# A change to a kernel

A Trainium2 kernel in raw Bass. Each change is traced through the code before it is run; then its result is given, and at the end why.

## The inputs

From the reference program:

~~~python
kernel_name = 'mk_xattn_seq_d2_seqx_r8_3dee25'
~~~

The reference program's inputs, by name, type and shape:

~~~text
x: float32 [2, 512, 128]
ctx_1024: float32 [2, 77, 128]
L0_xattn_ln1_g: float32 [128]
L0_xattn_ln1_b: float32 [128]
L0_xattn_ln2_g: float32 [128]
L0_xattn_ln2_b: float32 [128]
L0_xattn_ln3_g: float32 [128]
L0_xattn_ln3_b: float32 [128]
L0_xattn_a1_wq: float32 [128, 128]
L0_xattn_a1_wk: float32 [128, 128]
L0_xattn_a1_wv: float32 [128, 128]
L0_xattn_a1_wo: float32 [128, 128]
L0_xattn_a1_bo: float32 [128]
L0_xattn_a2_wq: float32 [128, 128]
L0_xattn_a2_wk: float32 [128, 128]
L0_xattn_a2_wv: float32 [128, 128]
L0_xattn_a2_wo: float32 [128, 128]
L0_xattn_a2_bo: float32 [128]
L0_xattn_ff_w1: float32 [128, 1024]
L0_xattn_ff_b1: float32 [1024]
L0_xattn_ff_w2: float32 [512, 128]
L0_xattn_ff_b2: float32 [128]
L0_xattn_d_q1: float32 [1]
L0_xattn_d_k1: float32 [1]
L0_xattn_d_v1: float32 [1]
L0_xattn_d_w1: float32 [1]
L0_xattn_d_q2: float32 [1]
L0_xattn_d_k2: float32 [1]
L0_xattn_d_v2: float32 [1]
L0_xattn_d_w2: float32 [1]
L1_xattn_W_qkv: float32 [128, 384]
L1_xattn_W_self_out: float32 [128, 128]
L1_xattn_W_q: float32 [128, 128]
L1_xattn_W_kv: float32 [128, 256]
L1_xattn_W_cross_out: float32 [128, 128]
L1_xattn_W1: float32 [128, 512]
L1_xattn_b1: float32 [512]
L1_xattn_W2: float32 [512, 128]
L1_xattn_b2: float32 [128]
L1_xattn_ln1_scale: float32 [128]
L1_xattn_ln1_bias: float32 [128]
L1_xattn_ln2_scale: float32 [128]
L1_xattn_ln2_bias: float32 [128]
L1_xattn_ln3_scale: float32 [128]
L1_xattn_ln3_bias: float32 [128]
~~~

## The kernel

This version passes the check below. Parts that the changes do not touch are left out, as marked.

~~~python
import struct
from contextlib import ExitStack
import concourse.bass as bass
from concourse import mybir
F32 = mybir.dt.float32
BF16 = mybir.dt.bfloat16
FP16 = mybir.dt.float16
ALU = mybir.AluOpType
ACT = mybir.ActivationFunctionType
AX = mybir.AxisListType
P = 128
B, N, M = 2, 512, 77
H, DH = 16, 8
NB = N // P
F1 = 1024
F2 = 512
NC = F2 // P
VE = DH + 1
SCALE = float(DH) ** -0.5
EPS0, EPS1 = 1e-5, 1e-6
RND = 1.5 * 2.0 ** 23
H16 = 1024.0
TOP = 255.0
TOP2 = struct.unpack("<f", struct.pack("<HH", 0x437F, 0x437F))[0]
HV = 8
BIG = 1.0e30
PARTS = 3
STACKS = 5
DATA = PARTS * PARTS * DH
ROWS = DATA + PARTS
assert ROWS <= P
G4 = 4
ONES2 = struct.unpack("<f", struct.pack("<HH", 0x3F80, 0x3F80))[0]
# ... lines 34 to 43 stand in the diff
GH = 4
LN_NAMES = ["L0_xattn_ln1_g", "L0_xattn_ln1_b", "L0_xattn_ln2_g", "L0_xattn_ln2_b", "L0_xattn_ln3_g", "L0_xattn_ln3_b",
            "L1_xattn_ln1_scale", "L1_xattn_ln1_bias", "L1_xattn_ln2_scale", "L1_xattn_ln2_bias",
            "L1_xattn_ln3_scale", "L1_xattn_ln3_bias"]
VROWS = len(LN_NAMES) + F1 // P + F2 // P
COL_B1_0 = len(LN_NAMES)
COL_B1_1 = COL_B1_0 + F1 // P
SCALARS = ["L0_xattn_d_q1", "L0_xattn_d_k1", "L0_xattn_d_v1", "L0_xattn_d_w1",
           "L0_xattn_d_q2", "L0_xattn_d_k2", "L0_xattn_d_v2", "L0_xattn_d_w2"]
SQUARE = ["L0_xattn_a1_wq", "L0_xattn_a1_wk", "L0_xattn_a1_wv", "L0_xattn_a1_wo",
          "L0_xattn_a2_wq", "L0_xattn_a2_wk", "L0_xattn_a2_wv", "L0_xattn_a2_wo",
          "L1_xattn_W_self_out", "L1_xattn_W_q", "L1_xattn_W_cross_out"]
BIASES = ["L0_xattn_a1_bo", "L0_xattn_a2_bo", "L0_xattn_ff_b2", "L1_xattn_b2"]
def build(nc, ins, out):
    ctx = ExitStack()
    with ctx:
        def sb(name, shape, dt=F32):
            return ctx.enter_context(nc.sbuf_tensor(name, shape, dt))
        def sem(name):
            return ctx.enter_context(nc.semaphore(name))
        x = sb("x", [P, B * NB, P])
        xhat = sb("xhat", [P, B * NB, P])
        nT = sb("nT", [P, B * N])
        stats = sb("stats", [P, B * NB, 6])
        mv = sb("mv", [P, B * NB, 2])
        vareps = sb("vareps", [P, B * NB])
        rstd = sb("rstd", [P, B * NB])
        neghalf = sb("neghalf", [P, NB])
        ident = sb("ident", [P, P])
        ident16 = sb("ident16", [P, P], FP16)
        identb = sb("identb", [P, P], BF16)
        mask_qk = sb("mask_qk", [P, P], BF16)
        mask_kq = sb("mask_kq", [P, P], BF16)
        headmask = sb("headmask", [P, H])
        headmask4 = sb("headmask4", [P, G4])
        ones_k = sb("ones_k", [PARTS, N], BF16)
        ones_row = sb("ones_row", [1, P])
        scal_row = sb("scal_row", [1, 8])
        scal = sb("scal", [P, 8])
        rscal = sb("rscal", [P, 8])
        lgs = sb("lgs", [P, 2])
        ods = sb("ods", [P, 2])
        vrows = sb("vrows", [VROWS, P])
        cols = sb("cols", [P, VROWS])
        wsq = {n: sb("w_" + n, [P, P]) for n in SQUARE}
        wqkv = sb("wqkv", [P, 3 * P])
        wkv = sb("wkv", [P, 2 * P])
        bias_bc = {n: sb("bc_" + n, [P, P]) for n in BIASES}
        ffw1 = sb("ffw1", [P, F1])
        ffw2 = sb("ffw2", [P, NC, P])
        w1 = sb("w1", [P, F2])
        w2 = sb("w2", [P, NC, P])
        ctx_tok = sb("ctx_tok", [M, B, P])
        ctxT = sb("ctxT", [P, B * M])
        qt = sb("qt", [P, N])
        qt2 = sb("qt2", [P, N])
        qi = sb("qi", [P, B * N], BF16)
        vi = sb("vi", [P, B * NB * P], BF16)
        q_st = sb("q_st", [P, B * H * N], BF16)
        k_st = sb("k_st", [P, B * H * N], BF16)
        k_z = k_st[:].rearrange("p (b t g n) -> p b t g n", b=B, t=G4, g=G4)
        q4 = q_st[:, 0:B * G4 * N].rearrange("p (b t n) -> p b t n", b=B, t=G4)
        kparts = q_st[:, B * G4 * N:B * (G4 + PARTS) * N].rearrange("p (b t n) -> p b t n", b=B, t=PARTS)
        zeros = sb("zeros", [P, N], BF16)
        groupmask = sb("groupmask", [P, G4])
        place_q = sb("place_q", [32, P], BF16)
# ... lines 110 to 144 left out
        k1m = arena[:, 3 * N:7 * N].rearrange("p (g n) -> p g n", g=G4)
        qraw = [arena[:, 7 * N:8 * N], qt[:]]
# ... lines 147 to 151 left out
        nmp = sb("nmp", [P, NB, PARTS, H], BF16)
        nmT = sb("nmT", [PARTS * H, N], BF16)
        pt1 = arena[:].rearrange("p (r g n) -> p r g n", r=2, g=GH)
        gact = sb("gact", [P, 2, N])
        gg = arena[:, GH * HW:GH * HW + NC * B * N].rearrange("p (c n) -> p c n", c=NC)
        ps = ctx.enter_context(nc.psum_tensor("ps", [P, 8, N], F32))
        scr_i = nc.dram_tensor("scr_i", [B, 1 + PARTS, P, N], BF16, kind="Internal").ap()
        scr_q = nc.dram_tensor("scr_q", [B, PARTS + 1, P, N], BF16, kind="Internal").ap()
        scr_k = nc.dram_tensor("scr_k", [B, PARTS + 1, P, N], BF16, kind="Internal").ap()
        scr_m = nc.dram_tensor("scr_m", [B, PARTS * H, N], BF16, kind="Internal").ap()
        ld = {n: sem("ld_" + n) for n in ["x0", "x1", "ln1", "rows", "scal", "w_a1", "w_ctx", "w_a2", "wo", "ctx",
                                          "bias", "ff", "l1a", "l1b"]}
        k_ident, k_head, k_rest, k_ids = (sem("k_" + n) for n in ["ident", "head", "rest", "ids"])
        consts_dve = sem("consts_dve")
        cols_ps = sem("cols_ps")
        cols_all = sem("cols_all")
        ln_chain, ln_var, ln_rstd, ln_xhat, ln_T, ln_out = (sem("ln_" + n) for n in
                                                            ["chain", "var", "rstd", "xhat", "T", "out"])
        res_ready = sem("res_ready")
        proj_done = sem("proj_done")
        qchain, qclip, q_int = (sem(n) for n in ["qchain", "qclip", "q_int"])
        i_hi, i_r, i_mid, i_lo, i_place, i_ps, i_q0, i_k0, i_zeros = (sem("i_" + n) for n in
            ["hi", "r", "mid", "lo", "place", "ps", "q0", "k0", "zeros"])
        i_scr, i_stk, i_fill = ([sem(n + str(b)) for b in range(B)] for n in ["i_scr", "i_stk", "i_fill"])
        a_scores, a_max, a_exp, a_rec, a_scaled, a_quant, a_T, a_evac, a_pv = (sem("a_" + n) for n in
            ["scores", "max", "exp", "rec", "scaled", "quant", "T", "evac", "pv"])
        o_tok, o_T, o_Ts, o_wo = (sem("o_" + n) for n in ["tok", "T", "Ts", "wo"])
        c_ready, c_kv1, c_bd = (sem("c_" + n) for n in ["ready", "kv1", "bd"])
        bias_in = sem("bias_in")
        ctx_T = sem("ctx_T")
        ctx_Ts = sem("ctx_Ts")
        x_scores, x_max, x_sub, x_exp, x_chain, x_norm, x_16, x_T0, x_T1, x_pv = (sem("x_" + n) for n in
            ["scores", "max", "sub", "exp", "chain", "norm", "16", "T0", "T1", "pv"])
        x_evac0, x_evac1, c_top, c_neg = (sem(n) for n in ["x_evac0", "x_evac1", "c_top", "c_neg"])
        y_scores, y_max, y_sub, y_exp, y_T, y_evac, y_pv, y_ox, y_oT, y_rec, y_norm = (sem("y_" + n) for n in
            ["scores", "max", "sub", "exp", "T", "evac", "pv", "ox", "oT", "rec", "norm"])
        f_mm, f_act, f_mul, f_out, g_mm, g_act, g_out = (sem("f_" + n) for n in
            ["mm", "act", "mul", "out", "mm1", "act1", "out1"])
        s_hi, s_r, s_mid, s_lo, s_v, s_ones, y_q, s_raw, s_k1 = (sem("s_" + n) for n in
            ["hi", "r", "mid", "lo", "v", "ones", "yq", "raw", "k1"])
        k_ones = sem("k_ones")
        k_head4 = sem("k_head4")
        q_early, q_late, k_early, k_late = ([sem(n + str(b)) for b in range(B)]
                                            for n in ["q_early", "q_late", "k_early", "k_late"])
        s_stk = {n + str(b): sem("s_stk_" + n + str(b)) for n in "qk" for b in range(B)}
        m_scores, m_max, m_chain, m_parts, m_T, m_Ts, m_scr, m_row = (sem("m_" + n) for n in
            ["scores", "max", "chain", "parts", "T", "Ts", "scr", "row"])
        p_scores, p_exp, p_pv, p_ox, p_T, p_rec, p_norm = (sem("p_" + n) for n in
            ["scores", "exp", "pv", "ox", "T", "rec", "norm"])
        stored = sem("stored")
        block = ctx.enter_context(nc.Block())
        def tok(b):
            return slice(NB * b, NB * b + NB)
        def feat(b):
            return slice(N * b, N * b + N)
        def glue_banks(stage, b):
            if stage == 0 and b == 1:
                return 7, 7
            if stage == 1:
                return 6 + b, 6 + b
            if stage == 2 and b == 0:
                return 6, 6
            if stage == 4 and b == 1:
                return 7, 7
            return 4 * b, 4 * b + 1
# ... lines 217 to 223 stand in the diff
        def _(sp):
            xv = ins["x"].rearrange("b (n p) d -> p (b n) d", p=P)
            def row(n, r):
                return sp.dma_start(vrows[r:r + 1, :], ins[n].rearrange("(a n) -> a n", a=1))
            sp.dma_start(x[:, tok(0), :], xv[:, tok(0), :]).then_inc(ld["x0"], 16)
            for r in range(2):
                row(LN_NAMES[r], r).then_inc(ld["ln1"], 16)
            sp.dma_start(x[:, tok(1), :], xv[:, tok(1), :]).then_inc(ld["x1"], 16)
            for n in ["L0_xattn_a1_wq", "L0_xattn_a1_wk", "L0_xattn_a1_wv"]:
                sp.dma_start(wsq[n][:], ins[n]).then_inc(ld["w_a1"], 16)
            sp.dma_start(ctx_tok[:], ins["ctx_1024"].rearrange("b m d -> m b d")).then_inc(ld["ctx"], 16)
            for n in ["L0_xattn_a2_wk", "L0_xattn_a2_wv"]:
                sp.dma_start(wsq[n][:], ins[n]).then_inc(ld["w_ctx"], 16)
            sp.dma_start(wkv[:], ins["L1_xattn_W_kv"]).then_inc(ld["w_ctx"], 16)
            def fill(b):
                first = 1 - b
                n = G4 - first
                sp.dma_start(q4[:, b, first:, :], zeros[:].unsqueeze(1).to_broadcast([P, n, N])).then_inc(i_fill[b], 16)
                sp.dma_start(k_st[:, (b * G4 + first) * G4 * N:(b + 1) * H * N].rearrange("p (h n) -> p h n", n=N),
                             zeros[:].unsqueeze(1).to_broadcast([P, n * G4, N])).then_inc(i_fill[b], 16)
            sp.wait_ge(i_zeros, 1)
            fill(0)
            def place(b):
                first = 1 - b
                sp.wait_ge(q_int, [2, 5][b])
                sp.dma_start(scr_i[b, 0], qi[:, feat(b)]).then_inc(i_scr[b], 16)
                sp.wait_ge(i_lo, b + 1)
                sp.dma_start(scr_i[b, 1:].rearrange("t p n -> p t n"), kparts[:, b]).then_inc(i_scr[b], 16)
                sp.wait_ge(i_fill[b], 32)
                sp.wait_ge(i_scr[b], 32)
                for g in range(G4):
                    for p in range(PARTS):
                        at = 32 * g + DH * p
                        for dst, src in ((q4[at:at + DH, b, first:, :], 0), (k_z[at:at + DH, b, first:, g, :], 1 + p)):
                            sp.dma_start(dst,
                                         scr_i[b, src].rearrange("(t g d) n -> g d t n", t=G4, g=G4)[g, :, first:, :])\
                                .then_inc(i_stk[b], 16)
            place(0)
            for r in range(2, len(LN_NAMES)):
                row(LN_NAMES[r], r).then_inc(ld["rows"], 16)
            sp.dma_start(vrows[COL_B1_0:COL_B1_1, :], ins["L0_xattn_ff_b1"].rearrange("(a n) -> a n", n=P))\
                .then_inc(ld["rows"], 16)
            sp.dma_start(vrows[COL_B1_1:VROWS, :], ins["L1_xattn_b1"].rearrange("(a n) -> a n", n=P))\
                .then_inc(ld["rows"], 16)
            for n in BIASES:
                sp.dma_start(bias_bc[n][:], ins[n].partition_broadcast(P)).then_inc(ld["bias"], 16)
            for n in ["L0_xattn_a1_wo", "L0_xattn_a2_wo"]:
                sp.dma_start(wsq[n][:], ins[n]).then_inc(ld["wo"], 16)
            sp.dma_start(wsq["L0_xattn_a2_wq"][:], ins["L0_xattn_a2_wq"]).then_inc(ld["w_a2"], 16)
            sp.dma_start(ffw1[:], ins["L0_xattn_ff_w1"]).then_inc(ld["ff"], 16)
            sp.dma_start(ffw2[:], ins["L0_xattn_ff_w2"].rearrange("(c p) n -> p c n", p=P)).then_inc(ld["ff"], 16)
            sp.dma_start(wqkv[:], ins["L1_xattn_W_qkv"]).then_inc(ld["l1a"], 16)
            for n in ["L1_xattn_W_self_out", "L1_xattn_W_q", "L1_xattn_W_cross_out"]:
                sp.dma_start(wsq[n][:], ins[n]).then_inc(ld["l1a"], 16)
            sp.dma_start(w1[:], ins["L1_xattn_W1"]).then_inc(ld["l1b"], 16)
            sp.dma_start(w2[:], ins["L1_xattn_W2"].rearrange("(c p) n -> p c n", p=P)).then_inc(ld["l1b"], 16)
            fill(1)
            place(1)
            def by_head(t):
                return t.rearrange("(d h) n -> h d n", d=DH)
            def stack(dst, b, row, src):
                sem_ = s_stk[("q" if dst is q_st else "k") + str(b)]
                sp.dma_start(dst[row:row + src.shape[0] * DH, b * H * N:(b + 1) * H * N],
                             src.rearrange("t (d h) n -> (t d) (h n)", d=DH)).then_inc(sem_, 16)
            for b in range(B):
# ... lines 289 to 300 left out
                for at in (2, 3):
                    sp.dma_start(by_head(scr_k[b, at]), kp[b][:, 2, :]).then_inc(k_late[b], 16)
# ... lines 303 to 330 left out
        def _(pool):
# ... lines 332 to 374 left out
            def l1_constants():
                pool.memset(mask_qk[:], 0.0).then_inc(k_rest, 1)
                pool.memset(mask_kq[:], 0.0).then_inc(k_rest, 1)
                pool.wait_ge(k_rest, 3)
                pool.affine_select(out=mask_qk[:], in_=mask_qk[:], compare_op=ALU.is_ge, fill=-BIG, base=0,
# ... lines 380 to 422 left out
            def split(b):
                src = (qraw[b], kraw[b])
# ... lines 425 to 443 left out
        def _(act):
            for k, n in enumerate(SCALARS):
                act.dma_start(scal_row[0:1, k:k + 1], ins[n].rearrange("(a n) -> a n", a=1)).then_inc(ld["scal"], 16)
            def norm_out(g):
# ... lines 448 to 451 left out
                nc.scalar.activation(nT[:, feat(b)], ps[:, glue_banks(s, b)[0], :], ACT.Identity,
                                     bias=cols[:, 2 * s + 1:2 * s + 2], scale=cols[:, 2 * s:2 * s + 1])\
                    .then_inc(ln_out, 1)
            def out_T(g):
                b = g % B
                bank = glue_banks(after_attention(g), b)[0]
                act.wait_ge(o_T, g + 1)
                nc.scalar.activation(oT[:, feat(b)], ps[:, bank, :], ACT.Copy).then_inc(o_Ts, 1)
            def integers(n, dst, rows=P, width=N):
                act.wait_ge(qclip, n)
                nc.scalar.activation(dst, qt2[0:rows, 0:width], ACT.Copy, bias=-RND).then_inc(q_int, 1)
            act.wait_ge(k_ident, 4)
            nc.scalar.activation(ident16[:], ident[:], ACT.Copy).then_inc(k_ids, 1)
            nc.scalar.activation(identb[:], ident[:], ACT.Copy).then_inc(k_ids, 1)
# ... lines 466 to 474 left out
            integers(2, qi[:, feat(0)])
# ... lines 476 to 478 left out
            integers(3, vi[:, feat(0)])
# ... lines 480 to 514 left out
            for i in range(H):
# ... lines 516 to 522 left out
                if i == 7:
                    integers(5, qi[:, feat(1)])
                if i == 9:
                    integers(6, vi[:, feat(1)])
                if i == 10:
                    context_copy()
                if i == 12:
# ... lines 530 to 533 left out
                    integers(8, v2i[:].rearrange("m b n -> m (b n)"), rows=M, width=B * P)
# ... lines 535 to 541 left out
            integers(9, qi[:, feat(0)])
# ... lines 543 to 575 left out
            integers(10, qi[:, feat(1)])
# ... lines 577 to 602 left out
            def raw_copies(b):
# ... lines 604 to 606 left out
                nc.scalar.activation(qraw[b], ps[:, 4 * b + 1, :], ACT.Copy).then_inc(s_raw, 1)
            def high_parts(b):
                act.wait_ge(s_raw, 2 * b + 2)
                for src, dst in ((qraw[b], qp[b]), (kraw[b], kp[b])):
# ... lines 611 to 706 left out
            def relu(b, chunks):
                for c in chunks:
                    act.wait_ge(g_mm, NC * b + c + 1)
                    nc.scalar.activation(gg[:, c, feat(b)], ps[:, 4 * b + c, :], ACT.Relu,
# ... lines 711 to 717 left out
        def _(pe):
            mm = nc.tensor.matmul
# ... lines 720 to 726 left out
            def project(b, bank, w):
                return mm(ps[:, bank, :], w, nT[:, feat(b)], start=True, stop=True)
            def project_tok(b, bank, w):
                for n in range(NB):
                    t = mm(ps[:, bank, n * P:(n + 1) * P], nT[:, N * b + n * P:N * b + (n + 1) * P], w,
                           start=True, stop=True)
                return t
            def out_T(g):
                b = g % B
                bank = glue_banks(after_attention(g), b)[0]
                if g < 4:
                    pe.wait_ge(o_tok, g + 1)
                elif g < 6:
# ... lines 740 to 742 left out
                for n in range(NB):
                    t = pe.transpose(ps[:, bank, n * P:(n + 1) * P], otok[:, b, n * P:(n + 1) * P], ident[:])
                t.then_inc(o_T, 1)
            def out_proj(g, w):
                b = g % B
                bank = glue_banks(after_attention(g), b)[1]
                pe.wait_ge(o_Ts, g + 1)
                for n in range(NB):
                    t = mm(ps[:, bank, n * P:(n + 1) * P], oT[:, N * b + n * P:N * b + (n + 1) * P], w,
# ... lines 752 to 758 left out
            mm(ps[:, 6, 0:8], ones_row[:], scal_row[:], start=True, stop=True).then_inc(cols_ps, 1)
# ... lines 760 to 764 left out
            def prepare(u):
# ... lines 766 to 782 left out
                if u == 23:
                    pe.wait_ge(ld["w_ctx"], 48)
                    pe.wait_ge(ctx_Ts, 1)
                    mm(ps[:, 7, 0:B * M], wsq["L0_xattn_a2_wk"][:], ctxT[:], start=True, stop=True)
                    for b in range(B):
                        t = mm(ps[0:M, 7, 256 + b * P:256 + (b + 1) * P], ctxT[:, b * M:(b + 1) * M],
                               wsq["L0_xattn_a2_wv"][:], start=True, stop=True)
                    t.then_inc(c_ready, 1)
                if u == 28:
                    pe.wait_ge(qchain, 8)
                    pe.wait_ge(ld["rows"], 16 * len(LN_NAMES))
                    pe.transpose(ps[:, 7, 160:160 + VROWS], vrows[:], ident[0:VROWS, 0:VROWS])
                    mm(ps[:, 7, 0:B * M], wkv[:, 0:P], ctxT[:], start=True, stop=True)
                    for b in range(B):
                        t = mm(ps[0:M, 7, 256 + b * P:256 + (b + 1) * P], ctxT[:, b * M:(b + 1) * M],
                               wkv[:, P:2 * P], start=True, stop=True)
                    t.then_inc(cols_all, 1)
            def scores(u):
# ... lines 801 to 805 left out
                elif u == 2 * H:
# ... lines 807 to 809 left out
                for q in range(2):
                    if u >= 2:
                        pe.wait_ge(a_exp, 2 * u + q - 3)
                    at = (2 * j + q) * P
                    mm(ps[:, 2 * j + q, :], q4[:, b, t, at:at + P], k_z[:, b, t, g, :],
                       start=True, stop=True).then_inc(a_scores, 1)
            def transposes(u):
# ... lines 817 to 819 left out
                for _ in range(FILL_UNIT):
                    mm(ps[:, 4 + j, :], vi[:, 0:P], vi[:, feat(0)], start=True, stop=True)
                pe.wait_ge(a_quant, u + 1)
                for q in range(2):
                    for k in range(NB):
                        at = (q * NB + k) * P
                        t = pe.transpose(bank16(4 + j)[:, at:at + P], p16[:, i % 2, j, q, k * P:(k + 1) * P],
                                         ident16[:])
                t.then_inc(a_T, 1)
            def pv(u):
# ... lines 830 to 832 left out
                for q in range(2):
                    for k in range(NB):
                        at = (2 * j + q) * P + h * DH
                        w = (NB * b + k) * P + h * DH
                        t = mm(ps[:, 6 + b, at:at + DH], pT[:, j, q, k, :], vi[:, w:w + DH],
# ... lines 838 to 842 left out
            mm(ps[:, 4, :], place_q[:], qi[0:32, feat(0)], start=True, stop=True).then_inc(i_ps, 1)
            pe.wait_ge(i_lo, 1)
            for p in range(PARTS):
                t = mm(ps[:, 5, :], place_k[:, DH * (PARTS - p):DH * (PARTS - p) + P], kparts[0:32, 0, p, :],
# ... lines 847 to 855 left out
            def cross_scores(v):
                if v:
                    pe.wait_ge(x_sub, v)
                for k in range(4):
                    rows = slice(32 * k, 32 * k + 32)
                    t = mm(ps[:, k, 0:GH * M], qi[rows, v * P:(v + 1) * P], k2bd[rows, v // NB], start=True, stop=True)
# ... lines 862 to 870 left out
            def cross_pv(v):
# ... lines 872 to 876 left out
                for half, made in enumerate((x_evac0, x_evac1)):
                    if half == HV // 8:
                        mm(ps[:, 6 + b, row + HV * DH:row + P], top[:], v2i[:, b, HV * DH:P], start=True, stop=False)
                    pe.wait_ge(made, v + 1)
                    for h in range(8 * half, 8 * half + 8):
                        at = row + h * DH
                        vals = v2n if h >= HV else v2i
                        t = mm(ps[:, 6 + b, at:at + DH], xpT[:, h * P:(h + 1) * P],
# ... lines 885 to 887 left out
            for u in range(UNITS + 5):
# ... lines 889 to 898 left out
                if u < 4:
                    for _ in range(FILL):
                        mm(ps[:, 4, :], vi[:, 0:P] if u else qi[:, 0:P], qi[:, feat(0)], start=True, stop=True)
# ... lines 902 to 911 left out
                if u == UNITS + 3:
                    pe.wait_ge(a_exp, 2 * UNITS)
                    pe.wait_ge(c_bd, 2)
                    pe.wait_ge(q_int, 9)
                    cross_scores(0)
            out_T(1)
            pe.wait_ge(a_evac, UNITS)
            for v in range(1, B * NB + 1):
                if v == NB:
                    pe.wait_ge(q_int, 10)
                if v == 1:
                    out_proj(1, wsq["L0_xattn_a1_wo"][:])
                if v < B * NB:
                    cross_scores(v)
                if v >= 3:
                    cross_pv(v - 3)
                if v == B * NB:
                    out_proj(2, wsq["L0_xattn_a2_wo"][:])
                if v >= 2:
                    cross_T(v - 2)
                if v == B * NB - 1:
                    out_T(2)
                if v == 2:
                    norm_T(3)
                if v == 3:
                    project_q0(1)
            def first_product(b, chunks):
                pe.wait_ge(ln_out, 4 + b + 1)
                for c in chunks:
                    n = NC * b + c
                    if c >= 2:
                        pe.wait_ge(f_mul, n - 1)
                    mm(ps[:, 4 * b + 2 * (c % 2), :], ffw1[:, F2 + c * P:F2 + (c + 1) * P], nT[:, feat(b)],
                       start=True, stop=True)
                    mm(ps[:, 4 * b + 2 * (c % 2) + 1, :], ffw1[:, c * P:(c + 1) * P], nT[:, feat(b)],
                       start=True, stop=True).then_inc(f_mm, 1)
            norm_T(4)
            cross_T(B * NB - 1)
            cross_pv(B * NB - 2)
            pe.wait_ge(ld["ff"], 32)
            pe.wait_ge(x_sub, B * NB)
            first_product(0, (0,))
            cross_pv(B * NB - 1)
            def second_product(b, w, blocks=range(NB)):
                for n in blocks:
                    for c in range(NC):
                        t = mm(ps[:, 4 * b, n * P:(n + 1) * P], gg[:, c, N * b + n * P:N * b + (n + 1) * P], w[:, c, :],
                               start=(c == 0), stop=(c == NC - 1))
                return t
            def project_qkv(b):
                pe.wait_ge(ld["l1a"], 16 * 4)
                pe.wait_ge(ln_out, 6 + b + 1)
                for w in (1, 0):
                    project(b, 4 * b + 1 + w, wqkv[:, w * P:(w + 1) * P]).then_inc(proj_done, 1)
                project_tok(b, 4 * b + 3, wqkv[:, 2 * P:3 * P]).then_inc(proj_done, 1)
            first_product(0, (1,))
            out_T(3)
            first_product(0, (2,))
            out_proj(3, wsq["L0_xattn_a2_wo"][:])
            first_product(0, (3,))
            norm_T(5)
            pe.wait_ge(f_mul, NC)
            second_product(0, ffw2).then_inc(f_out, 1)
            first_product(1, (0, 1, 2))
            norm_T(6)
            first_product(1, (3,))
# ... lines 978 to 1021 stand in the diff
                       start=True, stop=False)
                    mm(ps[:, bank, q * P:n], identb[:], mask_qk[:], start=False, stop=True).then_inc(m_scores, 1)
            def shift_T(b):
                pe.wait_ge(m_parts, b + 1)
                for q in range(NB):
                    t = pe.transpose(ps[0:PARTS * H, 7 * (1 - b), :].bitcast(BF16)[:, q * P:(q + 1) * P],
                                     nmp[:, q].rearrange("p t h -> p (t h)"), identb[:])
                t.then_inc(m_T, 1)
            def project_q(b):
                pe.wait_ge(ln_out, 8 + b + 1)
                project(b, glue_banks(4, b)[1], wsq["L1_xattn_W_q"][:]).then_inc(proj_done, 1)
            def scores_T(i, blocks):
                for k in blocks:
                    n = N - k * P
                    if k < 3 and i:
                        pe.wait_ge(p_exp, 3 * i - 2 + k)
                    bank, at = [(2, 0), (3, 0), (4, 0), (3, N - P)][k]
                    mm(ps[:, bank, at:at + n], k_st[0:ROWS, i * N + k * P:i * N + (k + 1) * P],
                       q_st[0:ROWS, i * N + k * P:(i + 1) * N], start=True, stop=False)
                    t = mm(ps[:, bank, at:at + P], identb[:], mask_kq[:], start=False, stop=True)
                    if k != 1:
                        t.then_inc(p_scores, 1)
            def pv1(group, blocks):
                b, r = group // GH, group % 2
                for k in blocks:
                    if k == 0:
                        pe.wait_ge(p_exp, 3 * GH * (group + 1))
                        if group >= 2:
                            pe.wait_ge(p_ox, group - 1)
                    for g in range(GH):
                        w = (NB * b + k) * H * VE + ((group % GH) * GH + g) * VE
                        t = mm(ps[32 * g:32 * g + 32, 5 + r, k * P:N], v1[:, w:w + 32],
                               pt1[:, r, g, KOFF[k]:KOFF[k] + N - k * P],
                               start=(k == 0), stop=(k == NB - 1), skip_group_check=True)
                if NB - 1 in blocks:
                    t.then_inc(p_pv, 1)
            def out_T1(group):
                pe.wait_ge(p_ox, group + 1)
                if group:
                    pe.wait_ge(p_norm, group)
                for q in range(NB):
                    t = pe.transpose(ps[:, 7, q * P:(q + 1) * P], ox[:, q * P:(q + 1) * P], ident[:])
                t.then_inc(p_T, 1)
# ... lines 1065 to 1073 stand in the diff
            for i in range(H, H + AHEAD):
                max_scores(i, range(NB))
                keep_busy(FILL)
            pe.wait_ge(m_max, UNITS0 + NB * AHEAD)
            pe.wait_ge(s_stk["q0"], 16 * STACKS)
            pe.wait_ge(s_stk["k0"], 16 * STACKS)
            pe.wait_ge(s_ones, 16)
            pe.wait_ge(m_row, 16)
            for i in range(B * H):
                if i + AHEAD < H:
                    max_scores(i + AHEAD + H, (0, 1))
                if i == H - 4:
                    shift_T(1)
                if i == H:
                    pe.wait_ge(m_row, 32)
                scores_T(i, (0, 1, 3))
                if i + AHEAD < H:
                    max_scores(i + AHEAD + H, (2, 3))
                scores_T(i, (2,))
                if i < GH:
                    for _ in range(FILL):
                        mm(ps[:, 7, :], vi[:, 0:P], vi[:, feat(0)], start=True, stop=True)
                if i >= GH and i % GH < 3:
                    pv1(i // GH - 1, [(0,), (1,), (2, 3)][i % GH])
                if i >= GH and i % GH == 3:
                    out_T1(i // GH - 1)
                if i == H + 4:
                    out_T(4)
                if i == H + 6:
                    out_proj(4, wsq["L1_xattn_W_self_out"][:])
                if i == H + 9:
                    norm_T(8)
                if i == H + 11:
                    project_q(0)
            pv1(B * GH - 1, range(NB))
            out_T1(B * GH - 1)
            def cross1_scores(v):
                if v:
                    pe.wait_ge(y_sub, v)
                for k in range(4):
                    rows = slice(32 * k, 32 * k + 32)
                    t = mm(ps[:, k, 0:GH * M], gact[rows, v // NB, (v % NB) * P:(v % NB + 1) * P],
                           k1bd[rows, v // NB], start=True, stop=True)
                t.then_inc(y_scores, 1)
            def cross1_T(v):
                pe.wait_ge(y_exp, v + 1)
                for k in range(4):
                    if v or k >= 2:
                        pe.wait_ge(y_evac, 4 * v + k - 1)
                    for g in range(GH):
                        t = pe.transpose(ps[0:M, 4 + k % 2, g * P:(g + 1) * P], xpr[v % 2][:, GH * k + g, :], ident[:])
                    t.then_inc(y_T, 1)
            def cross1_pv(v):
                pe.wait_ge(y_evac, 4 * v + 4)
                if v:
                    pe.wait_ge(y_ox, v)
                for k in range(4):
                    for g in range(GH):
                        h = 4 * k + g
                        w = ((v // NB) * H + h) * VE
                        t = mm(ps[32 * g:32 * g + 32, 6, k * P:(k + 1) * P], v1x[:, w:w + 32],
                               xpT1[:, h * P:(h + 1) * P], start=True, stop=True,
                               skip_group_check=True)
                t.then_inc(y_pv, 1)
            def cross1_oT(v):
                pe.wait_ge(y_ox, v + 1)
# ... lines 1140 to 1173 left out
            def first_product1(b, chunks):
                pe.wait_ge(ln_out, 10 + b + 1)
                for c in chunks:
                    mm(ps[:, 4 * b + c, :], w1[:, c * P:(c + 1) * P], nT[:, feat(b)], start=True, stop=True)\
# ... lines 1178 to 1192 left out
        def _(dve):
# ... lines 1194 to 1227 left out
            def quantise(src, r, rows, n):
                if quantisations[0]:
                    dve.wait_ge(qclip, quantisations[0])
                ts(qt[0:rows, 0:n], src, r, RND, ALU.mult, ALU.add).then_inc(qchain, 1)
# ... lines 1232 to 1234 left out
                ts(qt2[0:rows, 0:n], qt[0:rows, 0:n], RND - 128.0, RND + 127.0, ALU.max, ALU.min).then_inc(qclip, 1)
# ... lines 1236 to 1244 left out
            nc.vector.tensor_reduce(headmask4[:], headmask[:].rearrange("p (k j) -> p j k", j=G4), AX.X, ALU.add)\
                .then_inc(k_head4, 1)
            nc.vector.tensor_reduce(groupmask[:], headmask[:].rearrange("p (g j) -> p g j", g=G4), AX.X, ALU.add)\
# ... lines 1248 to 1255 left out
            def project_quantise(n, bank, column):
                dve.wait_ge(proj_done, n)
                quantise(ps[:, bank, :], rscal[:, column:column + 1], P, N)
# ... lines 1259 to 1285 left out
            def row_max(i, j):
                dve.wait_ge(a_scores, 4 * i + 2 * j + 2)
                nc.vector.tensor_reduce(nmax[:, j, :], ps[:, 2 * j:2 * j + 2, :], AX.X, ALU.max, negate=True)\
# ... lines 1289 to 1361 left out
            def bc(t):
                return t[:].rearrange("p (k h) -> p k h", k=4).unsqueeze(3).to_broadcast([P, 4, 4, M])
            def shifted(v, scores_sem, max_sem, exp_sem, sub_sem):
                dve.wait_ge(scores_sem, v + 1)
                nc.vector.tensor_reduce(xmax[:].rearrange("p (k h) -> p k h", k=4), s_view, AX.X, ALU.max)\
                    .then_inc(max_sem, 1)
                dve.wait_ge(max_sem, v + 1)
                if not (isinstance(v, int) and v == 0):
                    dve.wait_ge(exp_sem, v)
                tt(heads4(xs), s_view, bc(xmax), ALU.subtract).then_inc(sub_sem, 1)
            def cross_rec(v, r):
                dve.wait_ge(x_exp, v + 1)
                nc.vector.tensor_reduce(xsum[:, r, :], xpr[r], AX.X, ALU.add).then_inc(x_chain, 1)
                dve.wait_ge(x_chain, 2 * v + 1)
                if not (isinstance(v, int) and v < 2):
                    dve.wait_ge(x_norm, v - 1)
                nc.vector.reciprocal(xrec[:, r, :], xsum[:, r, :]).then_inc(x_chain, 1)
            def cross_evac(v):
                dve.wait_ge(x_T0, v + 1)
                if not (isinstance(v, int) and v == 0):
                    dve.wait_ge(x_pv, v)
                ts(xpT[:, 0:HV * P], ps[0:M, 4, :].bitcast(FP16), H16, TOP, ALU.subtract, ALU.min).then_inc(x_evac0, 1)
            def cross_step(v, r):
                shifted(v, x_scores, x_max, x_exp, x_sub)
                cross_rec(v - 1, 1 - r)
                cross_evac(v - 2)
            dve.wait_ge(a_pv, 2 * B * H)
            output0(1, 0)
            shifted(0, x_scores, x_max, x_exp, x_sub)
            dve.wait_ge(o_wo, 2)
            residual(1, ps[:, 7, :])
            norm_stats(3, EPS0)
            shifted(1, x_scores, x_max, x_exp, x_sub)
            norm_apply(3)
            cross_rec(0, 0)
            cross_step(2, 0)
            add_bias(1, BIASES[1], 4, 4)
            cross_step(3, 1)
            quantise_q0(1)
            for v in range(4, B * NB - 1):
                cross_step(v, v % 2)
            dve.wait_ge(x_pv, NB)
            output0(0, 1)
            cross_step(B * NB - 1, 1)
            cross_rec(B * NB - 1, 1)
            dve.wait_ge(o_wo, 3)
            residual(0, ps[:, 6, :])
            norm_stats(4, EPS0)
            cross_evac(B * NB - 2)
            norm_apply(4)
            cross_evac(B * NB - 1)
            dve.wait_ge(x_pv, B * NB)
            output0(1, 1)
            add_bias(0, BIASES[2], 5, 5)
            def gate(b, c):
                dve.wait_ge(f_act, NC * b + c + 1)
                nc.vector.scalar_tensor_tensor(out=gg[:, c, feat(b)], in0=ps[:, 4 * b + 2 * (c % 2) + 1, :],
                                               scalar=cols[:, COL_B1_0 + c:COL_B1_0 + c + 1],
                                               in1=gact[:, c % 2, :], op0=ALU.add, op1=ALU.mult).then_inc(f_mul, 1)
            def values(b):
                dve.wait_ge(proj_done, 8 + 3 * b + 3)
                dve.wait_ge(k_rest, 6)
                nc.vector.tensor_copy(v1[:, NB * H * VE * b:NB * H * VE * (b + 1)]
                                      .rearrange("p (r e) -> p r e", e=VE)[:, :, 0:DH],
                                      ps[:, 4 * b + 3, :].rearrange("p (r e) -> p r e", e=DH)).then_inc(s_v, 1)
            def head_keys(g):
# ... lines 1428 to 1439 stand in the diff
            residual(1, ps[:, 5, :])
            norm_stats(5, EPS0)
            gate(0, 2)
            norm_apply(5)
            gate(0, 3)
            add_bias(1, BIASES[2], 6, 6)
            dve.wait_ge(f_out, 1)
            residual(0, ps[:, 0, :])
            norm_stats(6, EPS1)
            gate(1, 0)
            norm_apply(6)
            gate(1, 1)
            gate(1, 2)
            gate(1, 3)
            head_keys(0)
            values(0)
            head_keys(1)
# ... lines 1457 to 1471 stand in the diff
                    dve.wait_ge(m_scores, i * NB + q + 1 + UNITS0 - NB * H)
                    nc.vector.tensor_reduce(nmflat[:, bass.ds(i + (NB - 1) * H * b + H * q, 1)],
                                            ps[:, q % banks, 0:(q + 1) * P], AX.X, ALU.max, negate=True)\
                        .then_inc(m_max, 1)
            def shift_parts(b):
                src = nm[:, b].rearrange("p (q h) -> p q h", q=NB)
                r = nm_r[:, b].rearrange("p (q h) -> p q h", q=NB)
                dve.wait_ge(m_max, UNITS0 + NB * H * b)
                if b == 1:
                    dve.wait_ge(m_T, 1)
                nc.vector.tensor_copy(nmp[:, :, 0, :], src).then_inc(m_chain, 1)
                dve.wait_ge(m_chain, 3 * b + 1)
                tt(r, src, nmp[:, :, 0, :], ALU.subtract).then_inc(m_chain, 1)
                dve.wait_ge(m_chain, 3 * b + 2)
                nc.vector.tensor_copy(nmp[:, :, 1, :], r).then_inc(m_chain, 1)
                dve.wait_ge(m_chain, 3 * b + 3)
                tt(nmp[:, :, 2, :], r, nmp[:, :, 1, :], ALU.subtract).then_inc(m_parts, 1)
            o4 = ps[:, 7, :].rearrange("p (q g e) -> p q g e", q=4, e=32)
            grec4 = grec[:].rearrange("p (q g) -> p q g", q=4)
            def group_out(group, b):
                dve.wait_ge(p_T, group + 1)
                nc.vector.reciprocal(grec4, o4[:, :, :, DH]).then_inc(p_rec, 1)
                dve.wait_ge(p_rec, group + 1)
                dst = otok[:, b, :].rearrange("p (q r) -> p q r", q=NB)
                at = (group - b * GH) * GH * DH
                tt(dst[:, :, bass.ds(at, GH * DH)].rearrange("p q (g e) -> p q g e", e=DH), o4[:, :, :, 0:DH],
                   grec4.unsqueeze(3).to_broadcast([P, NB, GH, DH]), ALU.mult).then_inc(p_norm, 1)
            shift_parts(0)
            with dve.Fori(H, H + AHEAD) as i:
                max1(i, 1, NB)
            with dve.Fori(H + AHEAD, 2 * H - 2) as i:
                max1(i, 1, 2)
            group_out(0, 0)
            with dve.Fori(2 * H - 2, 2 * H) as i:
                max1(i, 1, 2)
            shift_parts(1)
            for k in range(1, GH):
                group_out(k, 0)
            dve.wait_ge(o_wo, 5)
            residual(0, ps[:, 1, :])
            norm_stats(8, EPS1)
            group_out(GH, 1)
            norm_apply(8)
            for k in range(GH + 1, B * GH):
                group_out(k, 1)
            oflat = otok[:].rearrange("p b n -> p (b n)")
            def cross1_out(v):
                dve.wait_ge(y_oT, v + 1)
                nc.vector.reciprocal(grec4, o4[:, :, :, DH]).then_inc(y_rec, 1)
                dve.wait_ge(y_rec, v + 1)
                tt(oflat[:, bass.ds(v * P, P)].rearrange("p (k g e) -> p k g e", k=4, e=DH), o4[:, :, :, 0:DH],
                   grec4.unsqueeze(3).to_broadcast([P, 4, GH, DH]), ALU.mult).then_inc(y_norm, 1)
            def cross1_step(v):
                shifted(v, y_scores, y_max, y_exp, y_sub)
                if not (isinstance(v, int) and v < 4):
                    cross1_out(v - 4)
            shifted(0, y_scores, y_max, y_exp, y_sub)
            dve.wait_ge(o_wo, 6)
            residual(1, ps[:, 7, :])
            norm_stats(9, EPS1)
            cross1_step(1)
            norm_apply(9)
            for v in range(2, 4):
                cross1_step(v)
            with dve.Fori(4, B * NB) as v:
                cross1_step(v)
# ... lines 1538 to 1571 left out
~~~

## The check

Each version is built for the chip and then run in the instruction-level simulator with its race detector on. The run must end, and the outputs must be finite and agree with the reference within bounds. A version can fail by a data race, a semaphore race, a deadlock, NaN or inf, wrong values, a read of memory that it has not written, or a refusal by the build. The simulator fills memory that was never written with NaN and refuses most reads of bytes that still belong to an earlier tile.

## Change 1, to the kernel above

~~~diff
--- before.py
+++ after.py
@@ -34,10 +34,12 @@
 HW = 5 * N // 2
 KOFF = [0, N, 2 * N, N + 384]
 AHEAD = 4
-FILL_FIRST = {0: 6, 1: 3}
-ORDER = (0, 2, 1, 3)
+MAX_UNITS = (((0, 0, 0), (0, 2, P)), ((0, 3, 0),), ((1, 0, 0), (1, 2, P)), ((1, 3, 0),), ((0, 1, 0), (1, 1, 2 * P)),
+             ((2, 0, 0), (2, 2, P)), ((2, 3, 0),), ((3, 0, 0), (3, 2, P)), ((3, 3, 0),), ((2, 1, 0), (3, 1, 2 * P)))
+UNIT_ENDS = (2, 3, 5, 6, 8, 10, 11, 13, 14, 16)
 UNITS0 = 16
-SINGLE = 5
+FILL_NORM = 6
+FILL_PROJ = 3
 FILL = 3
 FILL_WAIT = 10
 FILL_UNIT = 0
@@ -217,7 +219,7 @@
         def after_attention(g):
             return [1, 2, 4, 5][g // B]
         def unit_bank(u):
-            return 4 if u >= SINGLE and u % 2 else 0
+            return 4 if u >= 2 and u % 2 == 0 else 0
         def bank16(k):
             return ps[:, k, :].bitcast(FP16)
         @block.sync
@@ -978,44 +980,47 @@
             project_qkv(0)
             pe.wait_ge(f_mul, 2 * NC)
             second_product(1, ffw2).then_inc(f_out, 1)
+            def unread(n, bank):
+                for _ in range(n):
+                    mm(ps[:, bank, :], vi[:, 0:P], vi[:, feat(0)], start=True, stop=True)
             def max_unit(u):
-                g, q = u // NB, ORDER[u % NB]
-                n = (q + 1) * P
-                if u % NB == 0:
-                    pe.wait_ge(s_k1, g + 1)
                 if u == 0:
                     pe.wait_ge(s_raw, 2)
                     pe.wait_ge(s_v, 1)
-                elif u <= SINGLE - 1:
-                    pe.wait_ge(m_max, u)
-                elif u == SINGLE:
+                elif u == 1:
+                    pe.wait_ge(m_max, UNIT_ENDS[0])
+                elif u == 2:
                     pe.wait_ge(s_raw, 4)
                     pe.wait_ge(s_v, 2)
                 else:
-                    pe.wait_ge(m_max, u - 1)
+                    pe.wait_ge(m_max, UNIT_ENDS[u - 2])
                 bank = unit_bank(u)
-                for _ in range(FILL_FIRST.get(q, 0) if u >= SINGLE else 0):
-                    mm(ps[:, bank, :], vi[:, 0:P], vi[:, feat(0)], start=True, stop=True)
-                for k in range(4):
-                    rows = slice(32 * k, 32 * k + 32)
-                    mm(ps[:, bank + k, 0:n], qraw[0][rows, q * P:(q + 1) * P], k1m[rows, g, 0:n],
-                       start=True, stop=False)
-                for k in range(4):
-                    t = mm(ps[:, bank + k, q * P:n], identb[:], mask_qk[:], start=False, stop=True)
-                t.then_inc(m_scores, 1)
+                if u > 2:
+                    unread(3 if len(MAX_UNITS[u]) == 1 else 1, bank)
+                for g, q, at in MAX_UNITS[u]:
+                    n = (q + 1) * P
+                    pe.wait_ge(s_k1, g + 1)
+                    for k in range(4):
+                        rows = slice(32 * k, 32 * k + 32)
+                        mm(ps[:, bank + k, at:at + n], qraw[0][rows, q * P:(q + 1) * P], k1m[rows, g, 0:n],
+                           start=True, stop=False)
+                    for k in range(4):
+                        t = mm(ps[:, bank + k, at + q * P:at + n], identb[:], mask_qk[:], start=False, stop=True)
+                    t.then_inc(m_scores, 1)
             pe.wait_ge(k_rest, 6)
             max_unit(0)
-            max_unit(1)
+            unread(FILL_NORM, 6)
             norm_T(7)
+            unread(FILL_PROJ, 6)
             project_qkv(1)
-            for u in range(2, UNITS0):
+            for u in range(1, len(MAX_UNITS)):
                 max_unit(u)
             def max_scores(i, blocks):
                 for q in blocks:
                     n = (q + 1) * P
                     bank, ring = (q, NB) if i < H + AHEAD else (q % 2, 2)
                     if i == H:
-                        pe.wait_ge(m_max, UNITS0 - 1)
+                        pe.wait_ge(m_max, UNITS0)
                     else:
                         pe.wait_ge(m_max, UNITS0 + NB * (i - H) + q + 1 - ring)
                     mm(ps[:, bank, 0:n], q_st[0:DATA, i * N + q * P:i * N + n], k_st[0:DATA, i * N:i * N + n],
@@ -1065,9 +1070,8 @@
             def keep_busy(n):
                 for _ in range(n):
                     mm(ps[:, 4, :], vi[:, 0:P], qi[:, feat(0)], start=True, stop=True)
-            pe.wait_ge(m_max, UNITS0 - 1)
-            for _ in range(FILL_WAIT):
-                mm(ps[:, 0, :], vi[:, 0:P], vi[:, feat(0)], start=True, stop=True)
+            pe.wait_ge(m_max, UNIT_ENDS[-2])
+            unread(FILL_WAIT, 4)
             shift_T(0)
             pe.wait_ge(s_stk["q1"], 16 * STACKS)
             pe.wait_ge(s_stk["k1"], 16 * STACKS)
@@ -1428,12 +1432,12 @@
                 dve.wait_ge(s_raw, 1)
                 ts(k1m[:, g, :], kraw[0], headmask4[:, g:g + 1], None, ALU.mult).then_inc(s_k1, 1)
             nm0 = nm[:, 0].rearrange("p (q k g) -> p q g k", q=NB, g=G4)
-            def max_unit(u):
-                g, q = u // NB, ORDER[u % NB]
+            def max_piece(u, k):
+                g, q, at = MAX_UNITS[u][k]
                 bank = unit_bank(u)
-                dve.wait_ge(m_scores, u + 1)
-                nc.vector.tensor_reduce(nm0[:, q, g, :], ps[:, bank:bank + 4, 0:(q + 1) * P], AX.X, ALU.max, negate=True)\
-                    .then_inc(m_max, 1)
+                dve.wait_ge(m_scores, UNIT_ENDS[u] - len(MAX_UNITS[u]) + k + 1)
+                nc.vector.tensor_reduce(nm0[:, q, g, :], ps[:, bank:bank + 4, at:at + (q + 1) * P], AX.X, ALU.max,
+                                        negate=True).then_inc(m_max, 1)
             gate(0, 0)
             gate(0, 1)
             dve.wait_ge(o_wo, 4)
@@ -1457,15 +1461,15 @@
             dve.wait_ge(f_out, 2)
             residual(1, ps[:, 4, :])
             norm_stats(7, EPS1)
-            max_unit(0)
+            max_piece(0, 0)
             norm_apply(7)
+            max_piece(0, 1)
             for g in range(2, G4):
                 head_keys(g)
-            for u in range(1, SINGLE - 1):
-                max_unit(u)
             values(1)
-            for u in range(SINGLE - 1, UNITS0):
-                max_unit(u)
+            for u in range(1, len(MAX_UNITS)):
+                for k in range(len(MAX_UNITS[u])):
+                    max_piece(u, k)
             nmflat = nm[:].rearrange("p b n -> p (b n)")
             def max1(i, b, banks):
                 for q in range(NB):
~~~

### Trace

1. The hunks in order.
- Constants: `FILL_FIRST`, `ORDER` and `SINGLE` go. `MAX_UNITS` (10 units, 16 pieces `(g, q, at)`), `UNIT_ENDS`, `FILL_NORM` and `FILL_PROJ` arrive.
- `unit_bank`: banks 4-7 for even u >= 2, otherwise banks 0-3.
- PE `max_unit`: up to two pieces share a four-bank set, with one `m_scores` increment per piece. The waits on `m_max` and `s_k1` change.
- PE order: u0, six fillers in bank 6, `norm_T(7)`, three fillers, `project_qkv(1)`, then u1 to u9. `max_scores` at i == H waits for 16.
- PE before `shift_T(0)`: waits `m_max` >= 14, with fillers in bank 4.
- DVE `max_piece(u, k)`: reads columns `at:at+(q+1)*P` of four banks into `nm0`.
- DVE order: piece (0,0), `norm_apply(7)`, piece (0,1), `head_keys(2..3)`, `values(1)`, then the rest.

2. Do the tables agree? Piece counts are 2,1,2,1,2,2,1,2,1,2, so the running sums are 2,3,5,6,8,10,11,13,14,16, equal to `UNIT_ENDS`. For each g in 0..3 the q values 0, 2, 3 and 1 appear once, so all 16 (g, q) pairs are covered. The total equals `UNITS0`.

3. Do the columns fit? (q=0, at 0) covers 0:128 and (q=2, at 128) covers 128:512. q=3 covers 0:512. The paired q=1 pieces cover 0:256 and 256:512. Each matmul output stays inside one 2 KiB bank and the pieces do not overlap.

4. Does the second `start=True` spoil the first piece? In u0, bank 0 receives columns 0:128, then the mask product at 0:128 with `start=False`. Only afterwards does q=2 start at 128:512. Its start clears the bank's written bits but not the data, and piece 0 has no further product to add. Its own mask lands at `at+q*P` = 384:512, inside 128:512, where its bits are set. The values come out right.

5. Does the PE reuse a bank set too soon between units? u1 (banks 0-3) waits `m_max` >= 2, so both pieces of u0 have been read. u2 (banks 4-7) waits `s_raw` >= 4 and `s_v` >= 2. u3 waits `UNIT_ENDS[1]` = 3, so u1 is read. u4 waits 5, so u2 is read. Last, u9 (banks 0-3) waits `UNIT_ENDS[7]` = 13, so u7 is read. Reuse between units is closed.

6. Inside one unit, what separates the DVE's read of piece 0 from the PE's write of piece 1? In u0 the PE issues piece (0,0,0) into banks 0-3, and its last mask product carries `t.then_inc(m_scores, 1)`, giving 1. The next loop trip has only `pe.wait_ge(s_k1, g + 1)`, with g = 0, so it waits for 1. That was already supplied by `head_keys(0)`, before this max read. The PE then writes banks 0-3, columns 128:512, over all 128 output partitions.

The DVE side computes `UNIT_ENDS[0] - 2 + 0 + 1` = 1 and waits `m_scores` >= 1. It then reads `ps[:, 0:4, 0:128]`. No `m_max` wait stands between the PE's two pieces, and the DVE does not wait for `m_scores` 2 before its first read. The read and the second set of writes are unordered, in the same four banks and all four quadrants.

7. Do disjoint columns excuse this? No. The Trainium skill's PSUM page says a TensorE write and a VectorE read in one bank and quadrant at once raise PSUM_COLLISION, disjoint columns included, and that guarding must be by bank and quadrant, not by address. The hardware neither stalls nor arbitrates.

8. Might timing hide it in u0, since the DVE has `residual(1, ps[:, 4, :])` and `norm_stats(7)` first? Possibly, but that is no ordering. In a middle unit such as u5, the PE waits `UNIT_ENDS[3]` = 6, issues one filler, then (2,0,0) makes `m_scores` 9. The DVE's `max_piece(5, 0)` waits 10-2+0+1 = 9, while (2,2,128) goes on into banks 0-3 with `s_k1` >= 3 long met. u2, u4, u7, u8's neighbour u9 have the same form. In u9, piece (2,1,0) is readable at 15 while (3,1,256) is being written. When the DVE has caught up, the overlap is immediate.

9. Correction to step 8's list: the two-piece units are 0, 2, 4, 5, 7 and 9. u8 has one piece and is not affected.

10. Did the old code have this shape? It had one piece per unit: all eight products, one increment, then one read. The printed `scores_T` packs k=1 and k=3 into bank 3 and withholds the increment for k=1 (`if k != 1`), so that bank is announced after both are written. The new units lack that.

11. Do the new fillers collide? Bank 6 at `unread(FILL_NORM, 6)`: `pe.wait_ge(f_mul, 2 * NC)` precedes it. `gate(1, 3)` has therefore finished, and with it the activation from bank 6 that it waited for. `project_qkv(1)` writes bank 6 only afterwards, on the same engine. The fillers for u > 2 use the unit's own first bank, after the wait of step 5. `unread(FILL_WAIT, 4)` follows `m_max` >= 14, so u8 is read. These are closed.

12. Any cycle? DVE piece (0,1) needs `m_scores` 2, which `max_unit(0)` supplies before any wait on `m_max`. `values(1)` needs `proj_done` 14, from `project_qkv(1)`, issued before u1. u2 needs `s_v` 2, which follows `values(1)`. u5 needs `s_k1` 3, from `head_keys(2)`, which comes before `values(1)`. `shift_T(0)` needs `m_parts`, after `m_max` 16. No cycle is found.

13. Is the handover closed? `max_scores(8, ...)` writes banks 0-3 after `m_max` >= 16, so both pieces of u9 are read. The `max1` waits still start at 17. Users of the removed names in omitted lines cannot be judged.

14. Weighing: values, coverage, reuse between units and progress all hold. The one fault is the same-bank read and write inside every two-piece unit. It is unordered on every schedule and met first at u0. The remaining doubt is whether the detector judges by bank or only by bytes. The forecast is a data race of the PSUM bank kind.

Verdict before the run: it fails with a data race (chance of passing: 24 in 100).

### Result

The version failed with a data race.

~~~text
PsumBankConflict: PSUM bank conflict (core 0): DVE READ(ps) and the earlier PE WRITE(ps) both use PSUM bank 0, partitions 0-31, and nothing orders them: the earlier instruction is PE instruction #1616 and engine DVE is only synchronized with PE instructions through #1611.
Prior Instruction I-3602 :  PE Matmult out=[dt.float32@ps_set+384:[[4096, 128], [1, 128]]] in=[dt.bfloat16@mask_qk_set:[[128, 128], [1, 128]], dt.bfloat16@identb_set:[[128, 128], [1, 128]]] start_tensor_calc=False stop_tensor_calc=True tile_size=(128, 128) tile_position=(0, 0) 
Current Instruction I-5962 : DVE TensorReduce wait:S[m_scores]>=1 out=[dt.float32@nm_set:[[128, 128], [4, 4]]] in=[dt.float32@ps_set:[[4096, 128], [512, 4], [1, 128]]] op=AluOpType.max axis=AxisListType.X negate=True  update:S[m_max]++1
~~~

## Trying a fix

Step 6 found this: the DVE TensorReduce waiting `m_scores` >= 1 meets PE #1616, unit 0's second-piece mask product at `ps` +384 (128 + 2 * 128), past synchronized #1611. Each DVE piece must wait for its whole unit; one wait line serves all six paired units.

~~~diff
--- before.py
+++ after.py
@@ -1436,5 +1436,5 @@
                 g, q, at = MAX_UNITS[u][k]
                 bank = unit_bank(u)
-                dve.wait_ge(m_scores, UNIT_ENDS[u] - len(MAX_UNITS[u]) + k + 1)
+                dve.wait_ge(m_scores, UNIT_ENDS[u])
                 nc.vector.tensor_reduce(nm0[:, q, g, :], ps[:, bank:bank + 4, at:at + (q + 1) * P], AX.X, ALU.max,
                                         negate=True).then_inc(m_max, 1)
~~~

`UNIT_ENDS[u]` counts both pieces, so every write to the four banks precedes either read, and the next use of them waits on `m_max`. Totals stay 16, so `max1` still starts at 17. Unit 0 needs only `s_k1` 1 for both pieces, and all head keys precede later units, so no cycle appears. The remaining risk is a fault the first one hid, in filler banks or left-out lines. Chance of passing: 88 in 100.

The patched version passed the check.

The run confirms that waiting for `UNIT_ENDS[u]` clears the reported conflict and that no left-out line then fails the check; the patched version was not run on a chip. The patch cures the fault and keeps the packed units. It gives up only the overlap of a unit's first maximum with the writing of its second piece, which was the hazard. The try's "must wait for its whole unit" is too strict: a PE wait on `m_max` for the first piece's read, placed before the second piece's writes, would order the same accesses. That form was not run. The shared wait line also covers units 2, 4, 5, 7 and 9, so no other place needs mending.

## Why change 1 failed

The deciding rule is in the Trainium skill's page on PSUM: guard by bank and quadrant, not by address. Before the change a unit was one piece with one increment after its last product, so the reader's wait covered every write to its four banks.

A chip would be harmed if the accesses overlap: the skill page states PSUM_COLLISION, status 1004 and mostly wrong read data. That overlap on a chip is not run.

The trace in hindsight. The forecast was right, and step 6 decided it.

Step 13 is false in "`max_scores(8, ...)`": `H` is 16, so the call at `i == H` is `max_scores(16, ...)`. Its 17 is still right: 16·4 + 0 + 1 + 16 − 64.

The result settles step 14's doubt whether the detector judges "by bank or only by bytes": it objects to columns 0:128 against 384:512 in one bank. The patched version's pass supports steps 2 to 5 and 12 in the simulator. The later two-piece units 2, 4, 5, 7 and 9 had the same wait and the same fault by the code; no message names them.

To carry over. When a change packs two separately signalled matmul pieces into one PSUM bank, check that the first piece's read is ordered against the second piece's writes to that bank and quadrant, even where the columns are disjoint: either the reader waits for the last of those writes, or the PE waits for the read before the first of them.
